# A change to a kernel

A Trainium2 kernel in raw Bass. Each change is traced through the code before it is run; then its result is given, and at the end why.

## The inputs

The reference program's inputs, by name, type and shape:

~~~text
x: float32 [16, 128, 256]
ctx_1024: float32 [16, 128, 256]
mask_BxS2_bf0: bool [16, 128]
L0_attn_ln1_g: float32 [256]
L0_attn_ln1_b: float32 [256]
L0_attn_w_qkv: float32 [256, 768]
L0_attn_b_qkv: float32 [768]
L0_attn_w_out: float32 [256, 256]
L0_attn_b_out: float32 [256]
L0_attn_ln2_g: float32 [256]
L0_attn_ln2_b: float32 [256]
L0_attn_w1: float32 [256, 1024]
L0_attn_b1: float32 [1024]
L0_attn_w2: float32 [1024, 256]
L0_attn_b2: float32 [256]
L0_xattn_Wq: float32 [256, 256]
L0_xattn_bq: float32 [256]
L0_xattn_Wk: float32 [256, 256]
L0_xattn_bk: float32 [256]
L0_xattn_Wv: float32 [256, 256]
L0_xattn_bv: float32 [256]
L0_xattn_Wo: float32 [256, 256]
L0_xattn_bo: float32 [256]
L0_ffn_norm1_w: float32 [256]
L0_ffn_norm2_w: float32 [256]
L0_ffn_wq: float32 [256, 256]
L0_ffn_wk: float32 [256, 256]
L0_ffn_wv: float32 [256, 256]
L0_ffn_wo: float32 [256, 256]
L0_ffn_router_w: float32 [256, 8]
L0_ffn_sh_gate: float32 [256, 512]
L0_ffn_sh_up: float32 [256, 512]
L0_ffn_sh_down: float32 [512, 256]
L0_ffn_e_gate: float32 [8, 256, 512]
L0_ffn_e_up: float32 [8, 256, 512]
L0_ffn_e_down: float32 [8, 512, 256]
L1_attn_WQ: float32 [16, 16, 256]
L1_attn_WK: float32 [16, 16, 256]
L1_attn_WV: float32 [16, 16, 256]
L1_attn_WO: float32 [256, 256]
L1_attn_gamma: float32 [256]
L1_attn_beta: float32 [256]
L1_xattn_Wq: float32 [256, 256]
L1_xattn_bq: float32 [256]
L1_xattn_Wk: float32 [256, 256]
L1_xattn_bk: float32 [256]
L1_xattn_Wv: float32 [256, 256]
L1_xattn_bv: float32 [256]
L1_xattn_Wo: float32 [256, 256]
L1_xattn_bo: float32 [256]
L1_ffn_gate_w: float32 [16, 256]
L1_ffn_gate_b: float32 [16]
L1_ffn_We1: float32 [16, 256, 128]
L1_ffn_be1: float32 [16, 128]
L1_ffn_We2: float32 [16, 128, 256]
L1_ffn_be2: float32 [16, 256]
L1_ffn_We3: float32 [16, 256, 128]
L1_ffn_be3: float32 [16, 128]
L1_ffn_ws1: float32 [256, 256]
L1_ffn_bs1: float32 [256]
L1_ffn_ws2: float32 [256, 256]
L1_ffn_bs2: float32 [256]
L1_ffn_ws3: float32 [256, 256]
L1_ffn_bs3: float32 [256]
~~~

## The kernel

This version passes the check below. Parts that the changes do not touch are left out, as marked.

~~~python
import numpy as np
import concourse.bass as bass
from concourse import mybir
from contextlib import ExitStack
P = 128
D = 256
KC = D // P
NT = 16
H = 16
HD = D // H
HB = 4
NG = H // HB
# ... lines 13 to 18 left out
ATT0, XATT0, ATT1, RET, XATT1 = range(5)
CROSS = (XATT0, XATT1)
ROTARY = (XATT0, RET)
TWO_NORMS = (ATT0, ATT1)
BRANCH = (ATT0, ATT1)
OUT_BIAS = (ATT0, XATT0, XATT1)
MLP, MOE0, MOE1 = range(3)
# ... lines 26 to 63 left out
    for w, at in ((0, C_CAUSAL), (1, C_BAND)):
# ... lines 65 to 68 left out
    both = np.concatenate([halves.reshape(P, -1), np.eye(HALF, dtype=np.float32)[i % HALF]], 1)
# ... lines 70 to 115 left out
SOFTMAX = (ATT0, XATT0, ATT1, XATT1)
SOME = {"var2": TWO_NORMS, "rstd2": TWO_NORMS, "v_norm": TWO_NORMS, "base_sb": SOFTMAX, "swapped": ROTARY,
        "zmax_sb": (ATT0,), "zero_exp": (ATT0,), "pad_mask": (XATT0,), "pad_in": (XATT0,), "gn_var": (RET,),
        "gn_eps": (RET,), "gn_rstd": (RET,), "ke_sb": SOFTMAX, "nm_sb": SOFTMAX, "m_out": SOFTMAX, "inj_sb": SOFTMAX,
        "o_sb": (RET,), "rotated": ROTARY}
PER_TILE = {"s_out": (2, 2, 2, 0, 2), "s_max": (2, 2, 2, 0, 2), "st_out": (2,) * 5, "probs": (2,) * 5, "pv_out": (2,) * 5,
            "dve_ln": (2, 1, 1, 1, 1), "dve_nm": (4, 1, 1, 0, 1),
            "dve_o": (2, 1, 1, 1, 1), "pool_r": (2, 1, 2, 1, 1), "pool_m": (0, 2, 0, 2, 0)}
N_PER_TILE = {"lg_out": (0, 1, 1), "lg_sb": (0, 1, 1), "n_base": (2, 1, 1), "n_sq": (0, 1, 0)}
PIECES = 4
NEXT = {ATT0: MLP, ATT1: MOE0, XATT1: MOE1}
# ... lines 127 to 130 left out
def reached(name, tile, k=None):
    per = increments(name, tile.l)
    base = sum(increments(name, l) * NT for l in range(tile.l))
    return tile.t * per + (base + (per if k is None else k))
def build(nc, A):
# ... lines 136 to 139 left out
    with ctx:
# ... lines 141 to 269 left out
        ps = ctx.enter_context(nc.psum_tensor("ps", [P, 8, 512], f32))
# ... lines 271 to 287 left out
        S = {}
# ... lines 289 to 292 left out
        for name in ("var1 rstd1 u_norm var2 rstd2 v_norm base_sb uT_out hT_sb qk_out v_out qk_sb swapped rotated o_sb centred qe_sb ke_sb va_sb "
                     "s_out s_max st_out probs pv_out nm_sb m_out inj_sb zero_exp o_norm oT_out oT_sb y_out x_done "
                     "sum_sb sum_out ctx_in0 ctx_in1 ctx_in2 ctx_in3 pad_mask pad_in gn_var gn_rstd zmax_sb gn_eps dve_ln dve_nm dve_o pool_r pool_m "
                     "n_sq n_var n_rstd n_norm n_base n_out n_sb fT_hi_sb fT_sb lg_out lg_sb dve_n pool_n w_first_in "
# ... lines 297 to 299 left out
        def wait(eng, name, tile, k=None):
            if tile is not None:
                eng.wait_ge(S[name], reached(name, tile, k))
# ... lines 303 to 306 left out
        def n_reached(name, f, t, k=None):
            per = N_PER_TILE.get(name, (1, 1, 1))
            return t * per[f] + NT * sum(per[:f]) + (per[f] if k is None else k)
# ... lines 310 to 326 left out
        def normed(at, d=-2):
            tile = at.get(d)
            return tile if tile is not None and tile.l in NEXT else None
        def piece_of(at, ahead):
            tile = at.get(-2)
            if tile is None or tile.l not in NEXT or not isinstance(tile.t, int):
# ... lines 333 to 335 left out
        def gate_piece(at):
            tile = at.get(-2)
            if tile is None or tile.l != XATT1 or not isinstance(tile.t, int) or tile.t < GT:
# ... lines 339 to 402 left out
        LAST = {MLP: ATT0, MOE0: ATT1, MOE1: XATT1}
        block = ctx.enter_context(nc.Block())
        @block.sync
        def _(sp):
# ... lines 407 to 412 left out
            load_attention(ATT0)
# ... lines 414 to 423 left out
            def load_tiles(f):
                def load(j):
# ... lines 426 to 428 left out
                    elif j == 0 or f == MOE1:
                        wait(sp, "x_done", tiles_of(LAST[f], NT - 1))
                    elif j == 1:
# ... lines 432 to 465 left out
            def load_second():
                wait(sp, "x_done", tiles_of(ATT0, NT - 1))
                sp.dma_start(w_raw[:, 0:d_cols(MLP)], A["w_f%d" % MLP][1]).then_inc(S["w_raw_in"], 16)
                sp.wait_ge(S["acc_done"], units("acc_done", MLP, F_EXPERTS[MLP] - 1, GROUPS - 1, GT))
            def store_row(at):
                tile = normed(at)
                if tile is not None and NEXT[tile.l] != MLP:
                    f = NEXT[tile.l]
                    sp.wait_ge(S["n_norm"], n_reached("n_norm", f, tile.t))
# ... lines 475 to 477 left out
            def load_ctx(layers):
                def step(at):
                    if 3 in at and at[3].l in CROSS:
# ... lines 481 to 510 left out
        def _(pool):
# ... lines 512 to 609 left out
            def padding(tile):
                if tile.l == XATT0:
                    q, four = tile.q, tile.back(4)
                    if four is not None:
# ... lines 614 to 617 left out
            def base(tile):
# ... lines 619 to 621 left out
                if tile.l == ATT0 and isinstance(tile.t, int) and tile.t == 0:
# ... lines 623 to 628 left out
                else:
                    b = {ATT0: "bo0", XATT0: "xbo", XATT1: "ybo"}[tile.l]
                    nc.gpsimd.tensor_tensor(dst[:, t], src, row(b).unsqueeze(1), ALU.add).then_inc(S["base_sb"], 1)
            def norm_root(tile):
                if tile is None:
                    return
                f, p = NEXT[tile.l], tile.p
                wait_apart(pool, ("n_var", n_reached("n_var", f, tile.t)))
                per, eps = (1.0 / D, 1e-6) if f == MOE0 else (1.0, 1e-5)
                nc.gpsimd.tensor_scalar(eps_sum[:, p], mv[:, p, 1:2], per, eps, ALU.mult, ALU.add).then_inc(S["pool_n"], 1)
                pool.wait_ge(S["pool_n"], n_reached("pool_n", f, tile.t))
                nc.gpsimd.tensor_tensor(rstd[:, p, 0:1], eps_sum[:, p], half_neg[:, 0:1], ALU.pow).then_inc(S["n_rstd"], 1)
            def norm_base(tile):
                if tile is None:
                    return
                f, t = NEXT[tile.l], at_tile(tile.t)
                x, k = x_all[:, t], 0
                wait_apart(pool, ("n_norm", n_reached("n_norm", f, tile.t)))
# ... lines 647 to 649 left out
                if f != MOE0:
                    if k:
                        wait_apart(pool, ("n_base", n_reached("n_base", f, tile.t, k)))
                    nc.gpsimd.tensor_tensor(x, x, (row("b2") if f == MLP else bs2[:]).unsqueeze(1), ALU.add).then_inc(S["n_base"], 1)
            def norm_low(tile):
                if tile is None:
                    return
                f, t = NEXT[tile.l], at_tile(tile.t)
                wait_apart(pool, ("fT_hi_sb", n_reached("fT_hi_sb", f, tile.t)), ("n_base", n_reached("n_base", f, tile.t)))
                nc.gpsimd.tensor_tensor(fT_lo[:, t], hT_n[:, tile.p:tile.p + 1], fT_hi[:, t].bitcast(f32),
                                        ALU.subtract).then_inc(S["fT_sb"], 1)
            def first_low(at):
                k = piece_of(at, 1)
                if k is None:
                    return
                f = NEXT[at[-2].l]
# ... lines 666 to 672 left out
            def step(at):
# ... lines 674 to 677 left out
                norm_root(normed(at))
# ... lines 679 to 687 left out
                norm_base(normed(at))
                first_low(at)
                norm_low(normed(at))
# ... lines 691 to 702 left out
            pipeline(pool, (ATT0,), step)
# ... lines 704 to 718 left out
        def _(pe):
# ... lines 720 to 727 left out
            def by_query(tile, half):
                p, q, last = tile.p, tile.q, tile.back(1)
                if half == 0:
# ... lines 731 to 733 left out
                    if last is not None:
# ... lines 735 to 737 left out
                if tile.l in (ATT0, XATT1):
                    if tile.l == ATT0 and half == 0 and isinstance(tile.t, int) and tile.t == 0:
# ... lines 740 to 746 left out
            def by_key(tile, half):
# ... lines 748 to 753 left out
                elif tile.l != RET:
                    wait(pe, "probs", tile, 1)
                masked = tile.l in (ATT0, XATT0, XATT1)
                banks = [(first_key_bank(tile, half) + b, j) for b, j in enumerate(strips(half, True))]
                if tile.l in (ATT0, XATT1):
                    mask_halves(tile, [bank for bank, j in banks], 1)
                for bank, j in banks:
                    out = ps[:, bank, :].rearrange("p (h k) -> p h k", h=HB)
                    if tile.l == XATT0:
                        mm(out, pad_bf[strip(j), q], ones_bf[strip(j), :].unsqueeze(1).to_broadcast([SR, HB, P]), start=True, stop=False)
                if tile.l != RET:
                    for bank, j in banks:
                        mm(ps[:, bank, :].rearrange("p (h k) -> p h k", h=HB), ones_bf[strip(j), :], inj[strip(j)],
                           start=not masked, stop=False)
                return [(bank, j, kf[:, q], qe[:, q], tile.l == RET, "st_out", half) for bank, j in banks]
            def scores(products):
                done = {}
                for c in range(KC):
                    for bank, j, a, b, first, name, half in products:
                        done[name, half] = mm(ps[:, bank, c * D:(c + 1) * D], a[strip(j), c], b[strip(j), c].rearrange("p i k -> p (i k)"),
                                              start=first, stop=first or c == KC - 1)
                for (name, half), last in done.items():
                    last.then_inc(S[name], 1)
            def turn_in(tile, at):
                wait(pe, "v_norm" if tile.l in TWO_NORMS else "u_norm", tile)
                wait(pe, "hT_sb", tile.back(1))
                wait(pe, "oT_sb", last_turned(at))
                src = v if tile.l in TWO_NORMS else u
                for c in range(KC):
                    last = tr(ps[:, B_T, c * P:(c + 1) * P], src[:, tile.p, c * P:(c + 1) * P], ident)
                last.then_inc(S["uT_out"], 1)
            def last_turned(at):
                if -1 in at and at[-1].l != RET:
                    return at[-1]
                return at[-2] if -2 in at and at[-2].l == RET else None
            def turn_out(tile, at):
                wait(pe, "o_norm", tile)
                wait(pe, "hT_sb", at[2] if 2 in at else last_of(tile))
                wait(pe, "oT_sb", tile.back(1))
                for c in range(KC):
                    last = tr(ps[:, B_T, D + c * P:D + (c + 1) * P], o[:, tile.p, c * P:(c + 1) * P], ident)
                last.then_inc(S["oT_out"], 1)
            def last_of(tile):
                return tiles_of({ATT0: ATT0, XATT0: ATT1, ATT1: ATT1}.get(tile.l, XATT1), NT - 1)
            def project(tile, keys, n_last=None):
                p = tile.p
                w = w_of[tile.l % 2][:, W_QKV:W_O].rearrange("p (c n) -> p c n", c=KC)
                if not keys:
                    if isinstance(tile.t, int) and tile.t == 0:
# ... lines 803 to 813 stand in the diff
                        src = ctxT[:, tile.q] if m >= KC and tile.l in CROSS else hT[:, p]
                        last = mm(ps[:, B_QK, m * P:(m + 1) * P], w[:, c, m * P:(m + 1) * P], src[:, c, :],
                                  start=(c == 0), stop=(c == KC - 1))
                if keys:
                    last.then_inc(S["qk_out"], 1)
            def project_values(tile):
                w = w_of[tile.l % 2][:, W_QKV:W_O].rearrange("p (c n) -> p c n", c=KC)
                src = ctxT[:, tile.q] if tile.l in CROSS else hT[:, tile.p]
                last = tile.back(1)
                wait(pe, "va_sb", last)
                if tile.l == RET and isinstance(tile.t, int) and tile.t == 0:
                    pe.wait_ge(S["centred"], 1)
                if tile.back(3) is not None:
                    wait(pe, "x_done", tile.back(4) if tile.back(3).l == RET else tile.back(3))
                for c in range(KC):
                    last = mm(ps[:, B_V, 0:D], src[:, c, :], w[:, c, 2 * D:3 * D], start=(c == 0), stop=(c == KC - 1))
                last.then_inc(S["v_out"], 1)
            def out_project(tile, at):
                w = w_of[tile.l % 2][:, W_O:W_COLS].rearrange("p (c n) -> p c n", c=KC)
                wait(pe, "oT_sb", tile)
                wait(pe, "va_sb", at[1] if 1 in at else last_of(tile))
                wait(pe, "x_done", tile.back(1))
                for c in range(KC):
                    last = mm(output(tile), oT[:, tile.p, c, :], w[:, c, :], start=(c == 0), stop=(c == KC - 1))
                last.then_inc(S["y_out"], 1)
            def turn_maxima(tile):
                wait(pe, "nm_sb", tile)
                wait(pe, "probs", tile.back(1))
                tr(ps[:, 2, 0:P], nmx[:], ident).then_inc(S["m_out"], 1)
            def weigh_values(tile, half):
                if half == 0:
                    wait(pe, "va_sb", tile)
                    last = tile.back(1)
                    wait(pe, "o_sb" if last is not None and last.l == RET else "o_norm", last)
                wait(pe, "probs", tile, half + 1)
                for c in range(KC):
                    for j in strips(half, True):
                        for i in range(2):
                            h, n = c * 8 + 2 * j + i, 2 * c + i
                            last = mm(ps[VW * (h % HB):VW * (h % HB + 1), B_O, h // HB * P:(h // HB + 1) * P], va[:, tile.p, h, :],
                                      probsT_all[:, (j * HB + n) * P:(j * HB + n + 1) * P], start=True, stop=True)
                last.then_inc(S["pv_out"], 1)
            def turn_sums(tile):
                wait(pe, "sum_sb", tile)
                for g in range(NG):
                    last = tr(ps[:, B_O, g * P:(g + 1) * P], sumT[:, g * P:(g + 1) * P], ident)
                last.then_inc(S["sum_out"], 1)
            def turn_normed(tile, at):
                if tile is None:
                    return
                f, t = NEXT[tile.l], tile.t
                pe.wait_ge(S["n_norm"], n_reached("n_norm", f, t))
                if 2 in at:
                    wait(pe, "qk_sb", at[2])
                elif not (isinstance(t, int) and t == 0):
                    pe.wait_ge(S["n_sb"], n_reached("n_sb", f, t - 1))
                    if f != MLP:
                        pe.wait_ge(S["lg_sb"], n_reached("lg_sb", f, t - 1))
                for c in range(KC):
                    last = tr(ps[:, B_QK, c * P:(c + 1) * P], nv[:, tile.p, c * P:(c + 1) * P], ident)
                last.then_inc(S["n_out"], 1)
            def logits(tile):
                if tile is None or NEXT[tile.l] == MLP:
                    return
                f = NEXT[tile.l]
                w = router[:, :, 0:8] if f == MOE0 else router[:, :, 8:24]
                pe.wait_ge(S["n_sb"], n_reached("n_sb", f, tile.t))
                for c in range(KC):
                    last = mm(ps[:, B_QK, D:D + F_ROUTED[f]], hT_n[:, tile.p, c, :], w[:, c, :], start=(c == 0), stop=(c == KC - 1))
                last.then_inc(S["lg_out"], 1)
            def three(out, parts, first, last):
                for k, (a, b) in enumerate(parts):
                    ins = mm(out, a, b, start=first and k == 0, stop=last and k == 2)
                return ins
            def unit(f, e, p, g, fc):
                n, b = D_CHUNKS[f], buffer(f, p)
                q = g * n + fc
                for which, name, free in ((0, "gate_out", "act_done"), (1, "up_out", "h_done"))[:1 if f == MLP else 2]:
                    before_two = units(free, f, e, g, fc + 1 - 2)
                    if not (isinstance(before_two, int) and before_two <= 0):
                        pe.wait_ge(S[free], before_two)
                    for c in range(KC):
                        at = fc * f_cols(f) + (which * KC + c) * P if f == MOE1 else (which * KC + c) * n * P + fc * P
                        wh, wl = high(b, at, P), low(b, at, P)
                        xh, xl = fT_hi[:, g * GT:(g + 1) * GT, c, :], fT_lo[:, g * GT:(g + 1) * GT, c, :]
                        last = three(ps[:, 2 * which + q % 2, :].rearrange("p (t k) -> p t k", t=GT),
                                     ((wh, xh), (wh, xl), (wl, xh)), c == 0, c == KC - 1)
                    last.then_inc(S[name], 1)
            def units_ready(f, e, g):
                if g == 0:
                    pe.wait_ge(S["w_lo_sb"], weights_reached(f, e))
                if e == 0:
                    pe.wait_ge(S["fT_sb"], NT * f + (g + 1) * GT)
            def first_units(tile):
                if tile is None or not isinstance(tile.t, int) or tile.t != NT - 1 or NEXT[tile.l] == MOE1:
                    return
                f = NEXT[tile.l]
                units_ready(f, 0, 0)
                for fc in range(FIRST_UNITS[f]):
                    unit(f, 0, 0, 0, fc)
            def step(at):
                now, out, late = at.get(0), at.get(-1), at.get(-2)
                done = None if out and out.l == RET else out
                if late and late.l != RET:
# ... lines 918 to 927 stand in the diff
                if now and now.l == RET:
                    scores(by_key(now, 0) + by_key(now, 1))
                    if late:
                        turn_out(late, at)
                    if 1 in at:
                        project_values(at[1])
                    if late:
                        out_project(late, at)
                    weigh_values(now, 0)
                    if 3 in at:
                        turn_in(at[3], at)
                    if to_max:
                        scores(by_query(to_max, 0))
                    weigh_values(now, 1)
                    if to_max:
                        scores(by_query(to_max, 1))
                    return
                scores((by_query(to_max, 0) if to_max else []) + (by_key(now, 0) if now else []))
                if late:
                    turn_out(late, at)
                if done:
                    turn_out(done, at)
                if 1 in at:
                    project_values(at[1])
                if now:
                    weigh_values(now, 0)
                first_units(normed(at))
                turn_normed(normed(at), at)
                scores((by_query(to_max, 1) if to_max else []) + (by_key(now, 1) if now else []))
                if 3 in at:
                    turn_in(at[3], at)
                if late:
                    out_project(late, at)
                if done:
                    out_project(done, at)
                logits(normed(at))
                if now:
                    weigh_values(now, 1)
            def feed_forward(f):
                n = D_CHUNKS[f]
                def up(e, p, g):
                    units_ready(f, e, g)
                    for fc in range(FIRST_UNITS[f] if isinstance(e, int) and e == 0 and g == 0 else 0, n):
                        unit(f, e, p, g, fc)
                def down(e, p, g):
                    b, two = buffer(f, p), g % 2
                    at, per = ((1 if f == MLP else 2) * KC * n * P, D) if f != MOE1 else (2 * KC * P, f_cols(f))
                    if f != MOE1 and e == 0 and g == 0:
                        pe.wait_ge(S["n_sb"], NT * (f + 1))
                        if f != MLP:
                            pe.wait_ge(S["lg_sb"], NT * f)
# ... lines 979 to 990 left out
                def body(e, p):
                    for g in range(GROUPS):
# ... lines 993 to 999 left out
                        elif not (isinstance(e, int) and e == 0):
# ... lines 1001 to 1051 left out
                if f == MOE1:
                    late_ranks()
                    pe.wait_ge(S["n_sb"], NT * (f + 1))
                    pe.wait_ge(S["lg_sb"], NT * f)
# ... lines 1056 to 1131 left out
            pipeline(pe, (ATT0,), step)
# ... lines 1133 to 1140 left out
        def _(act):
            def copy(dst, src, scale=None, bias=None):
                if scale is None and bias is None:
                    return nc.scalar.activation(dst, src, ACT.Copy)
                return nc.scalar.activation(dst, src, ACT.Identity, scale=1.0 if scale is None else scale,
                                            bias=0.0 if bias is None else bias)
# ... lines 1147 to 1152 left out
            def exp_zero_keys(tile):
                if tile.l == ATT0:
                    wait(act, "zmax_sb", tile)
                    nc.scalar.activation(den[:, tile.p], zmax[:, tile.p], ACT.Exp, scale=HD ** -0.5).then_inc(S["zero_exp"], 1)
            def turn_in(tile):
# ... lines 1158 to 1160 left out
                gain, shift = {ATT0: ("ln1_g", "ln1_b"), ATT1: ("n1_w", None)}.get(tile.l, (None, None))
                if gain is None:
# ... lines 1163 to 1177 left out
            def queries_keys(tile):
                wait(act, "qk_out", tile)
                names = {ATT0: ("bq0", "bk0"), XATT0: ("xbq", "xbk"), XATT1: ("ybq", "ybk")}.get(tile.l)
                if tile.l in ROTARY:
                    if tile.back(1) is not None and tile.back(1).l in ROTARY:
# ... lines 1183 to 1188 left out
                if names is not None:
                    for m in range(2 * KC):
                        last = copy(dst[m], ps[:, B_QK, m * P:(m + 1) * P], None, vec(names[m // KC], m % KC))
                elif tile.l in ROTARY:
# ... lines 1193 to 1219 left out
            def norm_turned(tile):
                if tile is None:
                    return
                f, t, p = NEXT[tile.l], tile.t, tile.p
                act.wait_ge(S["n_out"], n_reached("n_out", f, t))
                if not isinstance(t, int) or t >= 1:
                    act.wait_ge(S["fT_sb"], n_reached("fT_sb", f, t - 1))
                    if f != MLP:
                        act.wait_ge(S["lg_out"], n_reached("lg_out", f, t - 1))
# ... lines 1229 to 1232 left out
                        last = copy(hT_n[:, p, c], ps[:, B_QK, c * P:(c + 1) * P], vec("ln2_g" if f == MLP else "n2_w", c),
                                    vec("ln2_b", c) if f == MLP else None)
                last.then_inc(S["n_sb"], 1)
            def norm_high(tile):
                if tile is None:
                    return
                f, t, p = NEXT[tile.l], tile.t, tile.p
                act.wait_ge(S["n_sb"], n_reached("n_sb", f, t))
                copy(fT_hi[:, at_tile(t)], hT_n[:, p:p + 1]).then_inc(S["fT_hi_sb"], 1)
            def take_logits(tile):
                if tile is None or NEXT[tile.l] == MLP:
                    return
                f, t = NEXT[tile.l], tile.t
                act.wait_ge(S["lg_out"], n_reached("lg_out", f, t))
                copy(lg[:, at_tile(t), 0:F_ROUTED[f]], ps[:, B_QK:B_QK + 1, D:D + F_ROUTED[f]]).then_inc(S["lg_sb"], 1)
            def first_high(at):
                k = piece_of(at, 0)
                if k is None:
                    return
                f = NEXT[at[-2].l]
                n, cols = d_cols(f), piece(f, k)
                act.wait_ge(S["w_first_in"], 16 * (f + 1))
                if k == PIECES - 1 and f != MOE0:
                    biases_of(f, 0, w_first, n)
                copy(w_hi[:, cols], w_first[:, cols]).then_inc(S["w_hi_sb"], 1)
            def biases_of(f, b, src, n):
                if f == MLP:
                    copy(f_bias[:, b, 0:D_CHUNKS[f]], src[:, n - D_CHUNKS[f]:n]).then_inc(S["f_bias_sb"], 1)
                else:
                    copy(f_bias[:, b].rearrange("p (e k) -> p e k", e=2),
                         src[:, 0:n].rearrange("p (e n) -> p e n", e=2)[:, :, n // 2 - 2:n // 2]).then_inc(S["f_bias_sb"], 1)
            def step(at):
                now, out, late = at.get(0), at.get(-1), at.get(-2)
                if 2 in at:
                    queries_keys(at[2])
                if out:
                    attended(out)
                if now:
                    exp(now, 0)
                if late and late.l == RET:
                    turn_out(late)
                if out and out.l != RET:
                    turn_out(out)
                if 1 in at:
                    values(at[1])
                if gate_piece(at) and gate_piece(at)[1] == 1:
                    gate_exp(MOE1, gate_piece(at)[0] * GT, (gate_piece(at)[0] + 1) * GT)
# ... lines 1280 to 1289 stand in the diff
                if 1 in at and at[1].l != RET:
                    exp_zero_keys(at[1])
                if 2 in at:
                    heads_apart(at[2])
            def gate_exp(f, first, end):
                E = F_ROUTED[f]
                act.wait_ge(S["gate_p"], 1 if f == MOE0 else 2 + end // GT)
                nc.scalar.activation(sc[:, first:end, 0:E], pr[:, first:end, 0:E], ACT.Exp).then_inc(S["act_gate"], 1)
            def nth_of_slots(f):
                act.wait_ge(S["tile_hot"], f - MLP)
                n = F_TILES[f]
                copy(tile_in[:, :, 0:n], slot_tile[:, :, 0:n], nth[:]).then_inc(S["tile_nth"], 1)
            def store_result(f, j):
                b = j % BUFS
                act.wait_ge(S["t_y"], tiles_before(f, j + 1))
                act.dma_start(back_dram[f][j * P:(j + 1) * P], y_sb[f][:, b]).then_inc(S["y_put%d" % b], 16)
            def weights_turned():
                act.wait_ge(S["combT_out"], 1)
                copy(combT[:].rearrange("p g k -> p (g k)"), ps[:, 6, :]).then_inc(S["combT_sb"], 1)
            def second_high(half):
                b, n = buffer(MLP, 1), d_cols(MLP)
                if half == 0:
                    act.wait_ge(S["w_raw_in"], 16)
                    biases_of(MLP, b, w_raw, n)
                last = copy(high(b, half * n // 2, n // 2), w_raw[:, half * n // 2:(half + 1) * n // 2])
                if half:
                    last.then_inc(S["w_hi_sb"], 1)
            def feed_forward(f):
                n = D_CHUNKS[f]
                def body(e, p):
                    last_expert = isinstance(e, int) and e == F_EXPERTS[f] - 1
                    for g in range(GROUPS):
                        for fc in range(n):
                            q = g * n + fc
                            act.wait_ge(S["gate_out"], units("gate_out", f, e, g, fc + 1))
                            src = ps[:, q % 2, :]
                            bias = f_bias[:, buffer(f, p), fc:fc + 1] if f != MOE1 else f_bias[:, buffer(f, p), 2 * fc:2 * fc + 1]
                            free = "hid_done" if f == MLP else "h_done"
                            used = units(free, f, e, g, fc + 1 - 2)
                            if not (isinstance(used, int) and used <= 0):
                                act.wait_ge(S[free], used)
                            if f == MLP:
                                nc.scalar.activation(h_tmp[:, q % 2, :], src, ACT.Gelu, bias=bias).then_inc(S["act_done"], 1)
                                act.wait_ge(S["act_done"], units("act_done", f, e, g, fc + 1))
                            else:
                                nc.scalar.activation(act_sb[:, q % 2, :], src, ACT.Silu,
                                                     bias=bias if f == MOE1 else 0.0).then_inc(S["act_done"], 1)
                                act.wait_ge(S["h_done"], units("h_done", f, e, g, fc + 1))
# ... lines 1338 to 1393 left out
            pipeline(act, (ATT0,), step)
# ... lines 1395 to 1406 left out
        def _(dve):
            tt, ts, stt = nc.vector.tensor_tensor, nc.vector.tensor_scalar, nc.vector.scalar_tensor_tensor
            chain = [0]
            def link(ins):
                ins.then_inc(S["gate"], 1)
                chain[0] += 1
                dve.wait_ge(S["gate"], chain[0])
# ... lines 1414 to 1417 left out
            def variance(tile):
                l, t = tile.l, tile.t
                if l == ATT0 and isinstance(t, int):
# ... lines 1421 to 1434 left out
            def normalise(tile):
                p, two = tile.p, tile.back(2)
                wait(dve, "rstd1", tile)
                if two is not None:
                    wait(dve, "uT_out", two)
                    if two.l != RET:
                        wait(dve, "base_sb", two)
                ts(u[:, p], x_tile(tile.t), mv[:, p, 0:1], rstd[:, p, 0:1], ALU.subtract, ALU.mult).then_inc(S["u_norm"], 1)
            def second_variance(tile):
                p = tile.p
                wait(dve, "u_norm", tile)
                if tile.l == ATT0:
                    moments(u[:, p], p, "var2", "dve_ln", reached("dve_ln", tile, 2))
                elif tile.l == ATT1:
                    nc.vector.tensor_tensor_reduce(v[:, p], u[:, p], u[:, p], 1.0 / D, 0.0, ALU.mult, ALU.add,
                                                   mv[:, p, 1:2]).then_inc(S["var2"], 1)
            def second_norm(tile):
                p = tile.p
                if tile.l in TWO_NORMS:
                    wait(dve, "rstd2", tile)
                    if tile.l == ATT0:
                        ts(v[:, p], u[:, p], mv[:, p, 0:1], rstd[:, p, 1:2], ALU.subtract, ALU.mult).then_inc(S["v_norm"], 1)
                    else:
                        ts(v[:, p], u[:, p], rstd[:, p, 1:2], None, ALU.mult).then_inc(S["v_norm"], 1)
            def decay(tile, half):
                wait(dve, "st_out", tile, half + 1)
                wait(dve, "pv_out", tile.back(1), half + 1)
                first = strips(half, True)[0]
                by_head = const[:, C_DECAY:C_COLS].rearrange("p (c j n) -> p j c n", c=KC, j=4)[:, first:first + 2]
                bank = first_key_bank(tile, half)
                tt(half_of(probsT_all, half).rearrange("p (j c n) -> p j c n", j=2, c=KC),
                   ps[:, bank:bank + 2].rearrange("p j (c n) -> p j c n", c=KC), by_head, ALU.mult).then_inc(S["probs"], 1)
            def maxima(tile, half):
                wait(dve, "s_out", tile, half + 1)
                m = negmax[:, tile.p, half * 8:half * 8 + 8]
                nc.vector.tensor_reduce(m, ps[:, 0:2].rearrange("p b (h k) -> p (b h) k", h=HB), AX.X, ALU.max,
                                        negate=True).then_inc(S["s_max"], 1)
            def split_maxima(tile):
                p = tile.p
                m = negmax[:, p].rearrange("p (j n) -> p j n", n=HB)
                by_strip = nmx[:].rearrange("p (j n) -> p j n", n=SR)
                hi, lo = by_strip[:, :, 0:HB], by_strip[:, :, HB:2 * HB]
                def link(ins, k):
                    ins.then_inc(S["dve_nm"], 1)
                    wait(dve, "dve_nm", tile, k)
                def cut_short(dst, src):
                    return ts(dst.bitcast(u32), src.bitcast(u32), 16, 16, ALU.logical_shift_right, ALU.logical_shift_left)
                wait(dve, "s_max", tile)
                if tile.back(1) is not None and tile.back(1).l != RET:
                    wait(dve, "m_out", tile.back(1))
                if tile.l == ATT0:
# ... lines 1486 to 1500 stand in the diff
                wait(dve, "m_out", tile)
                if tile.back(1) is not None and tile.back(1).l != RET:
                    wait(dve, "st_out", tile.back(1))
                tt(inj[:], ps[:, 2:3, 0:P].to_broadcast([P, HB, P]),
                   const[:, C_PICK:C_PICK + HB].unsqueeze(2).to_broadcast([P, HB, P]), ALU.mult).then_inc(S["inj_sb"], 1)
            def centre_values():
                dve.wait_ge(S["w_att%d" % (RET % 2)], 16 * (RET // 2 + 1))
                w = w_of[RET % 2][:, W_QKV:W_O].rearrange("p (c n) -> p c n", c=KC)[:, :, 2 * D:3 * D]
                for c in range(KC):
                    last = nc.vector.tensor_reduce(zmax[:, c], w[:, c].rearrange("p (h d) -> p h d", h=H), AX.X, ALU.add)
                link(last)
                link(ts(zmax[:], zmax[:], -1.0 / HD, None, ALU.mult))
                for c in range(KC):
                    by_head = w[:, c].rearrange("p (h d) -> p h d", h=H)
                    last = tt(by_head, by_head, zmax[:, c].unsqueeze(2).to_broadcast([P, H, HD]), ALU.add)
                last.then_inc(S["centred"], 1)
            def values(tile):
                p = tile.p
                if tile.l in (ATT1, RET):
                    return
                if tile.l == ATT0 and isinstance(tile.t, int) and tile.t == 0:
                    dve.wait_ge(S["rows_in"], 32)
                wait(dve, "v_out", tile)
                wait(dve, "pv_out", tile.back(2))
                dst = va[:, p, :, 0:HD]
                src = ps[:, B_V, 0:D].rearrange("p (h d) -> p h d", h=H)
                b = {ATT0: "bv0", XATT0: "xbv", XATT1: "ybv"}[tile.l]
                if b:
                    tt(dst, src, row(b).rearrange("p (h d) -> p h d", h=H), ALU.add).then_inc(S["va_sb"], 1)
            def swap(tile):
                if tile.l in ROTARY:
                    prev = tile.back(1)
                    free = [("rotated", reached("rotated", prev))] if prev is not None and prev.l in ROTARY else []
                    wait_apart(dve, ("qk_sb", reached("qk_sb", tile)), *free)
                    nc.vector.stream_shuffle(qk_swap[:], qk_raw[:], [i ^ 1 for i in range(32)]).then_inc(S["swapped"], 1)
            def rotate(tile):
                if tile.l in ROTARY:
                    wait(dve, "pool_m", tile)
                    if tile.l in SOFTMAX:
                        wait(dve, "s_out", tile.back(2))
                    wait(dve, "st_out", tile.back(4))
                    tt(qf[:, tile.p], qk_raw[:, 0:KC], qk_swap[:, 0:KC], ALU.add)
                    tt(kf[:, tile.q], qk_raw[:, KC:2 * KC], qk_swap[:, KC:2 * KC], ALU.add).then_inc(S["rotated"], 1)
            def attended(tile):
                p = tile.p
                def link(ins, k):
                    ins.then_inc(S["dve_o"], 1)
                    wait(dve, "dve_o", tile, k)
# ... lines 1549 to 1559 left out
                if tile.l == ATT0:
# ... lines 1561 to 1565 left out
                inv = zmax[:, p] if tile.l == ATT0 else den[:, p]
# ... lines 1567 to 1579 left out
            def norm_variance(tile):
                if tile is None:
                    return
                f, t, p = NEXT[tile.l], tile.t, tile.p
                used = [("n_var", n_reached("n_var", f, t - 1))] if f == MOE0 and (not isinstance(t, int) or t >= 1) else []
                wait_apart(dve, ("x_done", reached("x_done", tile)), *used)
                src = x_tile if f == MOE1 else r_tile
                if f == MOE0:
                    tt(n_square, src(t), src(t), ALU.mult).then_inc(S["n_sq"], 1)
                    dve.wait_ge(S["n_sq"], n_reached("n_sq", f, t))
# ... lines 1590 to 1592 left out
            def norm_rows(tile):
                if tile is None:
                    return
                f, t, p = NEXT[tile.l], tile.t, tile.p
                dve.wait_ge(S["n_rstd"], n_reached("n_rstd", f, t))
                if not isinstance(t, int) or t >= 1:
                    dve.wait_ge(S["n_out"], n_reached("n_out", f, t - 1))
                    if f != MLP:
                        dve.wait_ge(S["rows_out"], rows_stored(f, t - 1))
                src = x_tile if f == MOE1 else r_tile
                if f == MOE0:
                    ins = ts(nv[:, p], src(t), rstd[:, p, 0:1], None, ALU.mult)
                else:
                    ins = ts(nv[:, p], src(t), mv[:, p, 0:1], rstd[:, p, 0:1], ALU.subtract, ALU.mult)
                ins.then_inc(S["n_norm"], 1)
            def rooted(at):
                if 3 not in at or at[3].l == RET and at[3].t == 2:
                    return []
                tile = at[3]
                return [tile, tiles_of(RET, 2)] if tile.l == RET and tile.t == 1 else [tile]
            def combine_next(at):
                if 3 in at and at[3].l == RET and at[3].t + 1 < NT:
                    combine(MOE0, at[3].t + 1)
            def late_step(at, now, out, late):
                to_max = at[1] if 1 in at and at[1].l != RET else None
                if 3 in at:
                    variance(at[3])
                combine_next(at)
                if late:
                    head_norm(late)
                if 3 in at:
                    normalise(at[3])
                if 2 in at:
                    swap(at[2])
                if out:
                    attended(out)
                if 1 in at:
                    values(at[1])
                decay(now, 0)
                decay(now, 1)
                if 2 in at:
                    rotate(at[2])
                if to_max:
                    maxima(to_max, 0)
                    maxima(to_max, 1)
                    split_maxima(to_max)
                if late:
                    residual(late)
            def step(at):
                now, out, late = at.get(0), at.get(-1), at.get(-2)
                if late and late.l != RET:
                    late = None
                if now and now.l == RET:
                    late_step(at, now, out, late)
# ... lines 1647 to 1658 stand in the diff
                if out:
                    attended(out)
                if first:
                    normalise(first[0])
                    if first[0].l in TWO_NORMS:
                        second_variance(first[0])
                    if first[0].l == RET and first[0].t == 0:
                        combine_next(at)
                for tile in first[1:]:
                    variance(tile)
                    combine(MOE0, tile.t + 1)
                    normalise(tile)
                norm_rows(normed(at))
                if 2 in at:
                    swap(at[2])
                if to_max:
                    maxima(to_max, 0)
                if 3 in at:
                    second_norm(at[3])
                if 1 in at:
                    values(at[1])
                if gate_piece(at):
                    group, k = gate_piece(at)
                    for part_ in ((0,), (1, 2), (4,), (3,))[k] if group == GROUPS - 2 else (k,):
                        gate_moe1(group, part_)
                if 2 in at:
                    rotate(at[2])
                if to_max:
                    maxima(to_max, 1)
                    split_maxima(to_max)
                if late:
                    residual(late)
                if out and out.l != RET:
                    residual(out)
                zero_keys(to_max)
            ALL = (0, NT)
            def over(a, n):
                return a.unsqueeze(2).to_broadcast([P, a.shape[1], n])
            def softmax(f, half, blocks=ALL):
                E, b = F_ROUTED[f], slice(*blocks)
                L, pe_, se, red_ = lg[:, b, 0:E], pr[:, b, 0:E], sc[:, b, 0:E], red[:, b]
                if half == 0:
                    dve.wait_ge(S["lg_sb"], NT * (f - 1) + blocks[1])
                    link(nc.vector.tensor_reduce(red_, L, AX.X, ALU.max))
                    tt(pe_, L, over(red_, E), ALU.subtract).then_inc(S["gate_p"], 1)
                    return
                dve.wait_ge(S["act_gate"], 1 if f == MOE0 else 2 + blocks[1] // GT)
# ... lines 1706 to 1886 left out
            def feed_forward(f):
# ... lines 1888 to 1905 left out
                def add(e, p, g):
                    for j in range(GT):
# ... lines 1908 to 1911 left out
                        if isinstance(e, int) and e == 0:
                            dve.wait_ge(S["n_base"], n_reached("n_base", f, t))
                        tt(x_all[:, t], ps[:, 4 + j, 0:D], x_all[:, t], ALU.add).then_inc(S["acc_done"], 1)
                def body(e, p):
                    for g in range(GROUPS):
# ... lines 1917 to 1921 left out
                        elif not (isinstance(e, int) and e == 0):
# ... lines 1923 to 1987 left out
            def combine(f, t):
# ... lines 1989 to 1992 left out
                elif t == 0:
                    dve.wait_ge(S["back_first"], 16)
                elif t % GT == 0 or t == 1:
# ... lines 1996 to 2002 left out
            pipeline(dve, (ATT0,), step)
# ... lines 2004 to 2061 left out
~~~

## The check

Each version is built for the chip and then run in the instruction-level simulator with its race detector on. The run must end, and the outputs must be finite and agree with the reference within bounds. A version can fail by a data race, a semaphore race, a deadlock, NaN or inf, wrong values, a read of memory that it has not written, or a refusal by the build. The simulator fills memory that was never written with NaN and refuses most reads of bytes that still belong to an earlier tile.

## Change 1, to the kernel above

~~~diff
--- before.py
+++ after.py
@@ -803,11 +803,11 @@
                         pe.wait_ge(S["w_att%d" % (tile.l % 2)], 16 * (tile.l // 2 + 1))
                     if n_last is not None:
                         pe.wait_ge(S["n_sb"], n_reached("n_sb", NEXT[n_last.l], n_last.t))
-                        if NEXT[n_last.l] != MLP:
-                            pe.wait_ge(S["lg_sb"], n_reached("lg_sb", NEXT[n_last.l], n_last.t))
                     wait(pe, "hT_sb", tile)
                     wait(pe, "qk_sb", tile.back(1))
-                elif tile.l in CROSS:
+                if keys and n_last is not None and NEXT[n_last.l] != MLP:
+                    pe.wait_ge(S["lg_sb"], n_reached("lg_sb", NEXT[n_last.l], n_last.t))
+                if keys and tile.l in CROSS:
                     pe.wait_ge(S["ctx_in%d" % tile.q], (tile.t - tile.q) * 4 + 16 + 16 * (NT // 4) * CROSS.index(tile.l))
                 for m in range(KC, 2 * KC) if keys else range(KC):
                     for c in range(KC):
@@ -918,10 +918,12 @@
                     late = None
                 if 2 in at:
                     project(at[2], False, normed(at, -3))
-                if now and now.l != RET:
+                if now and now.l not in (ATT0, RET):
                     turn_maxima(now)
                 if 2 in at:
-                    project(at[2], True)
+                    project(at[2], True, normed(at, -3))
+                if now and now.l == ATT0:
+                    turn_maxima(now)
                 if out:
                     turn_sums(out)
                 to_max = at[1] if 1 in at and at[1].l != RET else None
@@ -1280,10 +1282,10 @@
                 norm_turned(normed(at))
                 if now:
                     exp(now, 1)
-                norm_high(normed(at))
                 if 3 in at:
                     turn_in(at[3])
                 take_logits(normed(at))
+                norm_high(normed(at))
                 if now:
                     weighed(now)
                 first_high(at)
@@ -1486,15 +1488,16 @@
                     link(ts(m, m, const[:, C_CLAMP:C_CLAMP + 1], None, ALU.min), 1)
                     link(cut_short(hi, m), 2)
                     link(tt(lo, m, hi, ALU.subtract), 3)
-                    link(cut_short(lo, lo), 4)
-                    tt(m, hi, lo, ALU.add).then_inc(S["nm_sb"], 1)
+                    cut_short(lo, lo).then_inc(S["nm_sb"], 1)
+                    wait(dve, "nm_sb", tile)
+                    tt(m, hi, lo, ALU.add).then_inc(S["dve_nm"], 1)
                     return
                 link(cut_short(hi, m), 1)
                 tt(lo, m, hi, ALU.subtract).then_inc(S["nm_sb"], 1)
             def zero_keys(tile):
                 if tile is not None and tile.l == ATT0:
                     p = tile.p
-                    wait(dve, "nm_sb", tile)
+                    wait(dve, "dve_nm", tile)
                     ts(zmax[:, p].rearrange("p (c j i) -> p j c i", c=KC, j=4), negmax[:, p].rearrange("p (j c i) -> p j c i", c=KC, j=4),
                        0.0, None, ALU.min).then_inc(S["zmax_sb"], 1)
             def inject(tile):
@@ -1647,12 +1650,14 @@
                     return
                 to_max = at[1] if 1 in at and at[1].l != RET else None
                 first = rooted(at)
+                if now and now.l == ATT0:
+                    inject(now)
                 if first and not first_crossed(first[0]):
                     variance(first[0])
                 norm_variance(normed(at))
                 if first and not (first[0].l == RET and first[0].t == 0):
                     combine_next(at)
-                if now:
+                if now and now.l != ATT0:
                     inject(now)
                 if late:
                     head_norm(late)
~~~

### Trace

1. The hunks, in order.
- `project`: the `lg_sb` wait leaves the query branch and becomes a wait of the key half; the `elif` on `CROSS` becomes `if keys and`. Touches PSUM bank `B_QK` and `S["lg_sb"]`.
- PE `step`: for ATT0, `turn_maxima(now)` moves behind the key projection; the key call also gets `normed(at, -3)`. Touches `B_QK`, bank 2, `nm_sb`, `m_out`.
- ACT `step`: `norm_high` moves behind `turn_in(at[3])` and `take_logits`. Touches `fT_hi`, `hT_n`, `fT_hi_sb`.
- `split_maxima`, ATT0: `nm_sb` is now incremented by the cut of `lo`; the add into `m` increments `dve_nm`. `zero_keys` waits on `dve_nm`.
- DVE `step`: for ATT0, `inject(now)` moves to the front.

2. Hunk 1, columns first. With P = 128 and D = 256, the query half (m = 0, 1) writes `ps[:, B_QK, 0:256]`, and the key half (m = 2, 3) writes columns 256 to 511. `logits` writes `ps[:, B_QK, D:D + F_ROUTED[f]]`, starting at column 256, and `take_logits` on ACT reads the same columns. Byte overlap therefore exists only between the key half and the logits, and the moved wait still precedes the key matmuls. Bytes are safe.

3. The bank is the next question: can the query matmuls write `B_QK` while `take_logits` reads it? Both cover 128 partitions of that bank. The Trainium skill's PSUM page states that two different engines on one bank × quadrant at once raise a collision, disjoint columns included, and that the guard should be by bank, not address. So an ordering is needed from the ACT read to the query half.

4. The waits left ahead of the query half are `n_sb` for `n_last`, `hT_sb` for `tile`, and `qk_sb` for `tile.back(1)`. Take a middle trip with at[-2] = ATT1 tile 4 and at[3] = ATT1 tile 9, when those tiles share the pipeline.
- In this step ACT runs `queries_keys(at[2])` (tile 8, giving `qk_sb`), `norm_turned` (tile 4, giving `n_sb`), `exp(now, 1)`, `turn_in(at[3])` (tile 9, whose `uT_out` is the turn feeding hT), then `take_logits` (tile 4).
- In the next step PE runs `project(tile 9, False, tile 4)`. It waits for `n_sb` of tile 4, `hT_sb` of tile 9 and `qk_sb` of tile 8.
- All three come from ACT work placed before `take_logits`. The body behind `hT_sb` is partly left out, but even ACT's whole `turn_in` is called before `take_logits`.

5. Could a PE wait between `logits` and the next query half close this? After `logits(normed(at))` the step has only `weigh_values(now, 1)`, which waits `wait(pe, "probs", tile, half + 1)`. For softmax layers that is filled by `exp(now, 1)`, which again precedes `take_logits` on ACT. The next step opens with `project(at[2], False, normed(at, -3))`. Nothing there requires `lg_sb`. The old line `pe.wait_ge(S["lg_sb"], ...)` was the only edge.

6. In the other direction, ACT waits for `lg_out` before the read and then reads with nothing holding PE back. PE may already be in the query matmuls of tile 9. For ATT1 tile 0 in the at[-2] place, `NEXT` is MOE0, so the pair first occurs on that tile's following step. XATT1 with MOE1 has the same pattern. ATT0 (MLP) has no logits and no such pair.

7. Is bank-level guarding really the convention of this code? `out_project` waits `va_sb` of at[1] and `turn_out` waits `hT_sb` of at[2], although the latter writes `B_T` columns D and up while the other turn uses 0 to D. That is ordering for a shared bank, not for bytes. The suspicion stays open and becomes a finding: PE write against ACT read on `B_QK`, unordered.

8. Hunk 2, deadlock check. `turn_maxima(now)` waits `nm_sb` from the previous step's `split_maxima`, and `probs` of `tile.back(1)`, also earlier. The key projection of ATT0 needs nothing from `turn_maxima`; `lg_sb` is skipped since `NEXT` is MLP, and ATT0 is not in `CROSS`. No cycle appears. The first trips, where n_last is None, skip the added wait.

9. Hunk 5 with hunk 2: DVE now begins an ATT0 step with `inject(now)`, waiting `m_out` and `st_out` of `tile.back(1)`. PE reaches `turn_maxima` after `hT_sb` and `qk_sb` of earlier steps only, so DVE work of the same step is not needed. `by_key` needs `inj`, now written earlier, which closes that.

10. Hunk 4 counts: `"dve_nm": (4, 1, 1, 0, 1)`. ATT0 links give 1, 2, 3, and the add gives 4. `nm_sb` still gets one per tile. `lo` is complete at `nm_sb`, and DVE waits on it before `tt(m, hi, lo, ALU.add)`, which the skill's warning on same-engine read-after-write requires. `turn_maxima` reads `nmx`, and the add writes `negmax`, so PE is not raced. `zero_keys` waits `dve_nm` to its fourth count, after the add. The next tile starts at 4t + 5. This closes.

11. Hunk 3: `norm_low` on Pool waits `fT_hi_sb`, which now follows ACT's `turn_in(at[3])` and `take_logits`. `logits` needs `n_sb`, not `fT_hi`, and `norm_turned` waits `fT_sb` only of tile t - 1. `first_units` at t = 15 needs `NT * f + GT`, four tiles already turned. A cycle could arise if Pool issued `rstd1` or `rstd2` of at[3] or an earlier-needed `base` after `norm_low`; Pool's lines 674 to 702 are partly left out, so this is not decided here. `hT_n` is rewritten two tiles later or in ACT order, behind `fT_sb`.

12. Weighing: the semaphore counts and the ATT0 reordering close. The firm fault is the query half on `B_QK` without an edge after `take_logits`. It is unordered for each ATT1 and XATT1 tile followed by another query projection. `weigh_values` may hide the overlap in time, but a detector that works on ordering would still see it. The Pool cycle is only a possibility behind unseen lines. The forecast is a PSUM bank conflict reported as a data race.

Verdict before the run: it fails with a data race (chance of passing: 22 in 100).

### Result

The version failed with a data race.

~~~text
PsumBankConflict: PSUM bank conflict (core 0): PE WRITE(ps) and the earlier Activation READ(ps) both use PSUM bank 6, partitions 0-31, and nothing orders them: the earlier instruction is Activation instruction #482 and engine PE is only synchronized with Activation instructions through #481.
Prior Instruction I-13897 : ACT Activation wait:S[lg_out]>=1 out=[dt.float32@scratch_set+640:[[1032, 128], [1, 8]]] in=[dt.float32@ps_set+3328:[[4096, 128], [1, 8]], 0, 1, 0] func=ActivationFunctionType.Copy  update:S[lg_sb]++1
Current Instruction I-8059 :  PE Matmult wait:S[qk_sb]>=R[PE_tmp_8056] out=[dt.float32@ps_set+3072:[[4096, 128], [1, 128]]] in=[dt.float32@hT_set+256:[[512, 128], [1, 128]], dt.float32@w_even_set:[[2048, 128], [1, 128]]] start_tensor_calc=True stop_tensor_calc=False tile_size=(128, 128) tile_position=(0, 0) 
~~~

## Trying a fix

Step 6 found this fault. PE's query matmul writes bank 6 from column 0 (`ps_set+3072`), unordered after ACT's `take_logits` read at column 256 (`ps_set+3328`), instruction #482; PE's waits reach only #481. The query half needs `lg_sb` again, which also orders the key half behind it.

~~~diff
--- before.py
+++ after.py
@@ -804,8 +804,8 @@
                     if n_last is not None:
                         pe.wait_ge(S["n_sb"], n_reached("n_sb", NEXT[n_last.l], n_last.t))
+                        if NEXT[n_last.l] != MLP:
+                            pe.wait_ge(S["lg_sb"], n_reached("lg_sb", NEXT[n_last.l], n_last.t))
                     wait(pe, "hT_sb", tile)
                     wait(pe, "qk_sb", tile.back(1))
-                if keys and n_last is not None and NEXT[n_last.l] != MLP:
-                    pe.wait_ge(S["lg_sb"], n_reached("lg_sb", NEXT[n_last.l], n_last.t))
                 if keys and tile.l in CROSS:
                     pe.wait_ge(S["ctx_in%d" % tile.q], (tile.t - tile.q) * 4 + 16 + 16 * (NT // 4) * CROSS.index(tile.l))
~~~

Every query half behind an ATT1 or XATT1 norm now waits for the ACT read of the same bank, and the key half follows it on PE. No count changes. `take_logits` needs only `lg_out` from the previous PE step, so the wait adds no cycle by itself. The moved `norm_high` and the early `inject` stay; a later fault in the ATT1 or XATT1 trips could still show, but the printed waits close there. Chance of passing: 88 in 100.

The patched version passed the check.

The run confirms that the `lg_sb` wait ahead of the query half cures the bank conflict; it was not run on a chip. The patch gives up the first hunk's later wait, so the query half no longer goes ahead of `take_logits`. The key call still passes `normed(at, -3)`, which now has no effect. The other moves passed only together, and none was tested alone. The forecast's "the printed waits close there" also leans on left-out lines.

## Why change 1 failed

The Trainium skill's PSUM page gives the rule: accesses by different engines are kept apart by bank × quadrant, disjoint columns included. Before the change, the `lg_sb` wait in the query half supplied that order, and the key half followed on the same engine.

On a chip nothing holds PE back either; the page says such an overlap raises `PSUM_COLLISION` and mostly corrupts the read. Whether the two meet in time there is not run.

The trace in hindsight. Steps 3 to 6 decided it and hold. Step 6's first pair, ATT1 tile 0 with MOE0, fits the message's `lg_out` count and its 8 columns, since MOE0's router slice is `0:8`. The result settles step 7's doubt about bank guarding and step 12's about `weigh_values`. The patched version keeps the moves of `norm_high`, `inject` and `turn_maxima` and the `nm_sb`/`dve_nm` split, so step 11's possible Pool cycle, left open on omitted lines, does not arise in the simulator. Step 4's increment of `hT_sb` lies in the left-out lines of `turn_in`; the message, with PE synchronized only through #481, bears out that it comes before the read.

To carry over. When a wait is moved past PSUM accesses because their columns are disjoint from what another engine still reads or writes, check whether both share a PSUM bank and quadrant, and whether any remaining wait is raised at or after that engine's access.
